# A change to a kernel

A Trainium2 kernel in Tile. Each change is traced through the code before it is run; then its result is given, and at the end why.

## The inputs

From the reference program:

~~~python
kernel_name = 'mk_gnn_resnorm_d2_gnn_r8_f751b6'
~~~

The reference program's inputs, by name, type and shape:

~~~text
x: float32 [6250, 128]
src: int32 [200000]
dst: int32 [200000]
edge_attr_128: float32 [200000, 128]
L0_gnn_Wq: float32 [8, 128, 16]
L0_gnn_Wk: float32 [8, 128, 16]
L0_gnn_Wv: float32 [8, 128, 16]
L0_gnn_Wke: float32 [8, 128, 16]
L0_gnn_Wve: float32 [8, 128, 16]
L0_gnn_gq: float32 [8, 16]
L0_gnn_bq: float32 [8, 16]
L0_gnn_gk: float32 [8, 16]
L0_gnn_bk: float32 [8, 16]
L0_gnn_gv: float32 [8, 16]
L0_gnn_bv: float32 [8, 16]
L0_gnn_gke: float32 [8, 16]
L0_gnn_bke: float32 [8, 16]
L0_gnn_gve: float32 [8, 16]
L0_gnn_bve: float32 [8, 16]
L0_gnn_relk_W: float32 [32, 16]
L0_gnn_relk_b: float32 [16]
L0_gnn_relk_g: float32 [16]
L0_gnn_relk_beta: float32 [16]
L0_gnn_relv_W: float32 [32, 16]
L0_gnn_relv_b: float32 [16]
L0_gnn_relv_g: float32 [16]
L0_gnn_relv_beta: float32 [16]
L0_gnn_z_W: float32 [16, 16]
L0_gnn_z_b: float32 [16]
L0_gnn_z_g: float32 [16]
L0_gnn_z_beta: float32 [16]
L1_gnn_W1: float32 [128, 128]
L1_gnn_b1: float32 [128]
L1_gnn_W2: float32 [128, 128]
L1_gnn_b2: float32 [128]
L1_gnn_W3: float32 [128, 128]
L1_gnn_b3: float32 [128]
~~~

## The kernel

This version passes the check below. Parts that the changes do not touch are left out, as marked.

~~~python
from contextlib import ExitStack
import numpy as np
import concourse.bass as bass
import concourse.tile as tile
from concourse import mybir
from concourse.bass import ds
FT = mybir.dt.float32
BF = mybir.dt.bfloat16
F16 = mybir.dt.float16
I32 = mybir.dt.int32
AF = mybir.ActivationFunctionType
OP = mybir.AluOpType
AX = mybir.AxisListType
PSUM = bass.MemoryType.PSUM
DRAM = bass.MemoryType.DRAM
N, E, H = 6250, 200000, 8
NTL = 49
NP = NTL * 128
NR = 6400
G, T = 56, 28
GE = G and T * 128
EP = G * GE
# ... lines 23 to 27 left out
VEC = ["gq", "bq", "gk", "bk", "gv", "bv", "gke", "bke", "gve", "bve",
       "kg", "kb", "kbeta", "vb", "vg", "vbeta", "b1", "b2", "b3"]
VI = {n: i for i, n in enumerate(VEC)}
class Gnn:
    def __init__(self, ctx, tc, et, xt, x, srcg, dstg, dstr, dstj, dstf, ds0, dge, srcf, wt, vec, blk, rows, wl, cst, out):
        self.ctx, self.tc, self.nc = ctx, tc, tc.nc
        self.et, self.xt, self.x, self.srcg, self.dstg = et, xt, x, srcg, dstg
        self.dstr, self.dstj, self.dstf, self.srcf = dstr, dstj, dstf, srcf
        self.ds0, self.dge = ds0, dge
        self.wt, self.vec, self.blk, self.rows, self.wl, self.cst, self.out = wt, vec, blk, rows, wl, cst, out
        self.run()
    def mark(self, name):
        pass
    def dram(self, name, shape, dt):
        return self.dpool.tile(shape, dt, name=name)
    def run(self):
        ctx, tc, nc = self.ctx, self.tc, self.nc
        self.dpool = ctx.enter_context(tc.tile_pool(name="dram", bufs=1, space=DRAM))
        self.cp = ctx.enter_context(tc.tile_pool(name="cp", bufs=1))
        self.TAB = self.dram("TAB", [NP, 240], FT)
        self.Q3 = self.dram("Q3", [NR, 384], BF)
# ... lines 49 to 66 stand in the diff
        self.fast_l1()
    def slow(self):
        self.sp = self.fp
        self.slow_l0()
        self.slow_l1()
    def consts(self):
        nc, cp = self.nc, self.cp
        self.ident = cp.tile([128, 128], FT, name="ident")
        nc.sync.dma_start(self.ident, self.cst[:, 248:376])
        self.bm8 = cp.tile([128, 8], FT, name="bm8")
        nc.vector.tensor_reduce(self.bm8, self.ident.rearrange("p (h d) -> p h d", d=16), axis=AX.X, op=OP.add)
        self.vc = cp.tile([128, len(VEC)], FT, name="vc")
        nc.scalar.dma_start(self.vc, self.vec)
        self.ones = cp.tile([128, 128], FT, name="ones128")
        nc.gpsimd.memset(self.ones, 1.0)
        self.eps = cp.tile([128, 1], FT, name="eps")
        nc.vector.memset(self.eps, EPS)
        self.pidx_i = cp.tile([128, 1], I32, name="pidx_i")
# ... lines 85 to 87 left out
        ii = cp.tile([128, 128], I32, name="iota_i")
# ... lines 89 to 92 left out
        nc.vector.tensor_scalar(self.par, self.pidx, 64.0, float(NTL), op0=OP.is_ge, op1=OP.mult)
        self.iob = cp.tile([128, 128], BF, name="iob")
        nc.vector.tensor_copy(self.iob, ii)
        self.identb = cp.tile([128, 128], BF, name="identb")
        nc.vector.tensor_copy(self.identb, self.ident)
        nd = self.nd = cp.tile([128, NR // 128], I32, name="nd")
        nc.gpsimd.iota(nd, pattern=[[128, NR // 128]], base=0, channel_multiplier=1)
        nc.sync.dma_start(self.NID.rearrange("(i p) o -> p (i o)", p=128), nd[:, :NTL])
# ... lines 101 to 107 left out
    def weights(self):
# ... lines 109 to 111 left out
        self.nwu = cp.tile([128, 360], FT, name="nwu")
        self.nwt = cp.tile([128, 368], FT, name="nwt")
        self.nct = cp.tile([128, 368], FT, name="nct")
        self.zm = cp.tile([128, 128], FT, name="zm")
        self.zrows = cp.tile([128, 3, 128], FT, name="zrows")
        nc.sync.dma_start(self.zrows, bass.AP(tensor=self.rows.tensor, offset=0, ap=[[0, 128], [128, 3], [1, 128]]))
        self.w123 = cp.tile([128, 3, 128], FT, name="w123")
        nc.sync.dma_start(self.w123, self.wl)
        with tc.tile_pool(name="wp", bufs=1) as wp, tc.tile_pool(name="wps", bufs=6, space=PSUM) as ps:
# ... lines 121 to 125 left out
            WQ, WK, WV, WKE, WVE = range(5)
            hp = wp.tile([128, 248], FT, name="hbpm")
            nc.sync.dma_start(hp, self.cst[:, 0:248])
            HB, PM = hp[:, 0:120], hp[:, 120:248]
            def mm(lhsT, rhs, n, dst):
                p = ps.tile([128, 512], FT, name="wpp")
                nc.tensor.matmul(p[:lhsT.shape[1], :n], lhsT, rhs, start=True, stop=True)
                self.flip = not self.flip
                if self.flip:
                    nc.vector.tensor_copy(dst, p[:lhsT.shape[1], :n])
                else:
                    nc.scalar.copy(dst, p[:lhsT.shape[1], :n])
            def mmw(i, m, n, dst):
# ... lines 139 to 152 stand in the diff
                mm(PM, z[:, :120], 120, m[:, :120])
                mmw(wi, m[:, :120], 120, dst)
            mq = wp.tile([128, 128], FT, name="mq")
            nc.vector.tensor_scalar(mq[:, :120], HB, self.col("kg"), 0.25, op0=OP.mult, op1=OP.mult)
            nc.vector.tensor_scalar(mq[:, 120:128], self.bm8, self.col("kbeta"), 0.25, op0=OP.mult, op1=OP.mult)
            z = wp.tile([128, 128], FT, name="wz", bufs=3)
# ... lines 159 to 170 stand in the diff
            nc.vector.tensor_copy(self.nct, p[:, :368])
            zl = wp.tile([128, 128], FT, name="wzl")
            nc.vector.tensor_scalar(zl[:, :120], HB, self.col("vg"), None, op0=OP.mult)
            nc.vector.tensor_scalar(zl[:, 120:128], self.bm8, self.col("vbeta"), None, op0=OP.mult)
            mm(zl, blk[:, 4, :], 128, self.zm)
    def rsq(self, out, in_, tmp):
# ... lines 177 to 220 stand in the diff
        nc.scalar.copy(outs[0], src)
        nc.gpsimd.tensor_sub(t, src, outs[0])
        nc.scalar.copy(outs[1], t)
        nc.gpsimd.tensor_sub(outs[2], t, outs[1])
    def flags(self):
        tc, nc, cp = self.tc, self.nc, self.cp
        W = EP // 128
        with tc.tile_pool(name="gp", bufs=1) as wk, tc.tile_pool(name="gps", bufs=1, space=PSUM) as ps:
            dt = wk.tile([128, W + 63], I32, name="dt")
            nc.sync.dma_start(dt, bass.AP(tensor=self.dstf.tensor, offset=0, ap=[[W, 128], [1, W + 63]]))
# ... lines 231 to 236 stand in the diff
            nc.vector.scalar_tensor_tensor(jf, dt[:, 0:W], 0.0, dt[:, 1:W + 1], op0=OP.add, op1=OP.is_gt, accum_out=v[:, 0:1])
            L = E - 127 * W
            for k, (p, c0, c1) in enumerate(((128, 0, L), (127, L, W))):
                nc.vector.scalar_tensor_tensor(jf[:p, c0:c1], dt[:p, c0:c1], 0.0, dt[:p, c0 + 63:c1 + 63],
                                               op0=OP.add, op1=OP.is_equal, accum_out=v[:p, 1 + k:2 + k])
            dgf = wk.tile([128, 2, G], FT, name="dgf")
            nc.vector.tensor_copy(dgf, dge)
            sp = wk.tile([128, G], FT, name="sp")
            nc.vector.tensor_sub(sp, dgf[:, 1, :], dgf[:, 0, :])
            nc.vector.tensor_scalar(sp, sp, -127.0, None, op0=OP.add)
            nc.vector.tensor_reduce(v[:, 3:4], sp, axis=AX.X, op=OP.max)
            nc.vector.tensor_reduce(v[:, 4:5], v[:, 0:4], axis=AX.X, op=OP.max)
            pv = ps.tile([1, 128], FT, name="ipv")
            nc.tensor.transpose(pv, v[:, 4:5], self.ident)
            vm = wk.tile([1, 1], FT, name="vm")
            nc.vector.tensor_reduce(vm, pv, axis=AX.X, op=OP.max)
            nc.vector.tensor_scalar(vm, vm, 0.0, None, op0=OP.is_le)
            fl = cp.tile([1, 1], I32, name="fl")
            nc.vector.tensor_copy(fl, vm)
            bgf = wk.tile([128, G], FT, name="bgf")
            self.bgi = cp.tile([128, G], I32, name="bgi")
# ... lines 258 to 344 stand in the diff
            def load(h):
                g, hf = divmod(h, 2)
                eb = EB[h] = w1.tile([128, HT_ * 128], FT, name="eb", bufs=3)
                nc.sync.dma_start(eb, self.et[g, :, hf * HT_ * 128:(hf + 1) * HT_ * 128])
                if hf == 0:
                    si = SI[g] = w1.tile([128, T], I32, name="si", bufs=3)
                    nc.sync.dma_start(si, self.srcg[g * 128:(g + 1) * 128, :])
            def load_g(g):
                oh = OH[g] = w1.tile([128, GE], BF, name="ohT", bufs=3)
                nc.sync.dma_start(oh, bass.AP(tensor=self.DREL.tensor, offset=self.DREL.offset + g * GE, ap=[[0, 128], [1, GE]]))
# ... lines 355 to 358 left out
            def load_q(g):
                qw = QW[g] = wk.tile([128, 384], BF, name="qw")
                nc.sync.dma_start(qw, self.Q3[ds(first(g), 128), :])
            def load_od(g):
                od = ODW[g] = w1.tile([128, 2], FT, name="odw", bufs=3)
                nc.sync.dma_start(od, self.OD[ds(first(g), 128), :])
            def onehot(g, a):
                s = slice(a * GE // 2, (a + 1) * GE // 2)
                nc.vector.tensor_scalar(OH[g][:, s], OH[g][:, s], self.pidx, None, op0=OP.is_equal)
            def u_pair(h, b):
                eb = EB[h]
                part = 0 if b < 4 else 1
                if b in (0, 4):
                    SQ["u", h, part] = w1.tile([128, 8, 240], FT, name="squ", tag="sq", bufs=3)
                sq = SQ["u", h, part]
                o = 2 * b - PARTS[part][0]
                pu = ps.tile([128, 2, 240], FT, name="pu", bufs=2)
                for k in range(2):
                    j = 2 * b + k
                    nc.tensor.matmul(pu[:, k, :], eb[:, j * 128:(j + 1) * 128], self.ewu, start=True, stop=True)
                nc.scalar.activation(sq[:, o:o + 2, :], pu, AF.Square)
            def red(kind, h, part, R):
                t0, t1 = PARTS[part]
                n = t1 - t0
                sq = SQ.pop((kind, h, part))
                if part == 0:
                    R[h] = w1.tile([128, HT_, 16], FT, name="r" + kind, bufs=2 if kind == "u" else 5)
                v = wk.tile([128, 128], FT, name="v", bufs=4)
                nc.vector.tensor_reduce(v[:, :n * 16], sq[:, :n, :].rearrange("p t (h d) -> p (t h) d", d=15), axis=AX.X, op=OP.add)
                self.rsq(R[h][:, t0:t1, :].rearrange("p t h -> p (t h)"), v[:, :n * 16], v[:, :n * 16])
            def t_pair(h, b):
                g, hf = divmod(h, 2)
                eb = EB[h]
                if b == 0:
                    Y[h] = w1.tile([128, HT_, 240], FT, name="y", bufs=5)
                y = Y[h]
                pt = ps.tile([128, 2, 240], FT, name="pt", bufs=2)
                for k in range(2):
                    j = 2 * b + k
                    nc.tensor.matmul(pt[:, k, :], eb[:, j * 128:(j + 1) * 128], self.ewt, start=True, stop=True)
                nc.vector.tensor_mul(y[:, 2 * b:2 * b + 2, :].rearrange("p t (h d) -> p (t h) d", d=15),
                                     pt.rearrange("p t (h d) -> p (t h) d", d=15),
                                     R1[h][:, 2 * b:2 * b + 2, :].rearrange("p t h -> p (t h)").unsqueeze(2).to_broadcast([128, 32, 15]))
                for k in range(2):
                    j = 2 * b + k
                    nc.gpsimd.indirect_dma_start(
                        out=y[:, j, :], out_offset=None, in_=self.TAB[:, :],
                        in_offset=bass.IndirectOffsetOnAxis(ap=SI[g][:, hf * HT_ + j:hf * HT_ + j + 1], axis=0),
                        compute_op=OP.add)
            def y2(h, part, a, n):
                if a == PARTS[part][0]:
                    SQ["y", h, part] = w1.tile([128, 8, 240], FT, name="sqy", tag="sq", bufs=3)
                sq = SQ["y", h, part]
                o = a - PARTS[part][0]
                nc.scalar.activation(sq[:, o:o + n, :], Y[h][:, a:a + n, :], AF.Square)
            def q_quad(h, b):
                g, hf = divmod(h, 2)
                t0 = 4 * b
                n = min(4, HT_ - t0)
                part = b // 2
                if b % 2 == 0:
                    SQ["p", h, part] = w1.tile([128, 8, 120], FT, name="pr", bufs=2)
                    if b == 0:
                        SQ["c", h] = wk.tile([128, HT_, 8], FT, name="cc")
# ... lines 423 to 425 left out
                for k in range(n):
                    j = hf * HT_ + t0 + k
# ... lines 428 to 431 left out
                nc.scalar.copy(SQ["c", h][:, t0:t0 + n, :], pq[:, :n, 120:128])
            def q_red(h, part):
                t0, t1 = PARTS[part]
                pr = SQ.pop(("p", h, part))
                if part == 0:
                    SQ["s", h] = wk.tile([128, HT_, 8], FT, name="s")
                nc.vector.tensor_reduce(SQ["s", h][:, t0:t1, :], hd(pr[:, :t1 - t0, :]), axis=AX.X, op=OP.add)
            def logits(h):
                g, hf = divmod(h, 2)
                s, cc = SQ.pop(("s", h)), SQ.pop(("c", h))
                if hf == 0:
                    QK[g] = w1.tile([128, T, 8], FT, name="qk", bufs=4)
                nc.gpsimd.tensor_mul(s, s, R2[h][:, :, 0:8])
                nc.gpsimd.tensor_add(QK[g][:, hf * HT_:(hf + 1) * HT_, :], s, cc)
                nc.sync.dma_start(QF[h * GE // 2:(h + 1) * GE // 2, :].rearrange("(p j) h -> p (j h)", j=HT_),
                                  QK[g][:, hf * HT_:(hf + 1) * HT_, :].rearrange("p j h -> p (j h)"))
            def lse_a(g):
                od = ODW[g]
                oi = wk.tile([128, 1], I32, name="oi")
                nc.vector.tensor_scalar(oi, od[:, 0:1], float(GE * (g + 1)), None, op0=OP.min)
                run = wk.tile([128, 512], FT, name="run")
                nc.gpsimd.indirect_dma_start(out=run, out_offset=None, in_=QF[:, :],
                                             in_offset=bass.IndirectOffsetOnAxis(ap=oi, axis=0))
                mk = wk.tile([128, 64], FT, name="mk")
                nc.vector.tensor_scalar(mk, self.iota[:, :64], od[:, 1:2], -BIG, op0=OP.is_ge, op1=OP.mult)
                SQ["l", g] = (run, mk)
            def lse_b(g):
                run, mk = SQ.pop(("l", g))
                xm = wk.tile([128, 8, 64], FT, name="xm")
                nc.gpsimd.tensor_add(xm, run.rearrange("p (s h) -> p h s", h=8), mk.unsqueeze(1).to_broadcast([128, 8, 64]))
# ... lines 462 to 464 left out
                nc.vector.tensor_scalar(nm, mx, -1.0, None, op0=OP.mult)
                se = wk.tile([128, 8], FT, name="se")
                for h in range(8):
                    nc.scalar.activation(xm[:, h, :], xm[:, h, :], AF.Exp, bias=nm[:, h:h + 1], accum_out=se[:, h:h + 1])
                nc.scalar.activation(se, se, AF.Ln)
                SQ["se", g] = (se, mx)
            def lse_c(g):
                se, mx = SQ.pop(("se", g))
                nc.vector.tensor_add(se, se, mx)
                l3 = wk.tile([128, 3, 8], BF, name="l3")
# ... lines 475 to 480 left out
            def lse_x(g, hf):
# ... lines 482 to 484 left out
                for j in range(hf * HT_, (hf + 1) * HT_):
                    for m in range(3):
                        nc.tensor.matmul(pl[:, j, :], OH[g][:, j * 128:(j + 1) * 128], L3[g][:, m, :], start=(m == 0), stop=(m == 2))
            def v_m(h):
                g, hf = divmod(h, 2)
                t0 = hf * HT_
                pl = L3["p", g]
                m = M[h] = wk.tile([128, HT_, 128], FT, name="m")
                nc.vector.tensor_sub(m[:, :, 120:128], QK[g][:, t0:t0 + HT_, :], pl[:, t0:t0 + HT_, :])
                wv = wk.tile([128, HT_, 8], FT, name="wv")
                nc.gpsimd.tensor_mul(wv, m[:, :, 120:128], R2[h][:, :, 8:16])
                nc.vector.tensor_mul(hd(m[:, :, 0:120]), hd(Y[h][:, :, 120:240]), wv.unsqueeze(3).to_broadcast([128, HT_, 8, 15]))
            def v_tr(h, b):
                g, hf = divmod(h, 2)
                t0 = 4 * b
                n = min(4, HT_ - t0)
                pE = ps.tile([128, 4, 128], BF, name="pE")
                for k in range(n):
                    j = hf * HT_ + t0 + k
                    nc.tensor.transpose(pE[:, k, :], OH[g][:, j * 128:(j + 1) * 128], self.identb)
                ohE = wk.tile([128, 4, 128], FT, name="ohE", bufs=3)
                nc.scalar.copy(ohE[:, :n, :], pE[:, :n, :])
                M["e", h, b] = ohE
            def v_seg(h, b):
                g, hf = divmod(h, 2)
                t0 = 4 * b
                n = min(4, HT_ - t0)
                ohE = M.pop(("e", h, b))
                if hf == 0 and b == 0:
                    ACC[g] = ps.tile([128, 128], FT, name="acc")
                for k in range(n):
                    j = hf * HT_ + t0 + k
                    nc.tensor.matmul(ACC[g], ohE[:, k, :], M[h][:, t0 + k, :], start=(j == 0), stop=(j == T - 1))
            def v_out(g):
                ag = wk.tile([128, 128], FT, name="agw")
                nc.scalar.copy(ag, ACC.pop(g))
                nc.gpsimd.indirect_dma_start(out=self.AGG[:, :], in_=ag, in_offset=None, compute_op=OP.add,
                                             out_offset=bass.IndirectOffsetOnAxis(ap=self.bgi[:, g:g + 1], axis=0))
            odp = w1.tile([128, NB, 4], FT, name="odp")
            oi2 = w1.tile([128, NB, 2], I32, name="oip")
            nid2 = w1.tile([128, NB, 2], I32, name="nidp")
            sf = self.srcf.rearrange("(a b) -> a b", b=1)
            def slots_start():
                nc.gpsimd.memset(odp, 0.0)
                ov = self.OD.rearrange("(q two) o -> q (two o)", two=2)
                nc.sync.dma_start(odp[:, :NB - 1, :], ov[0:3072, :].rearrange("(k p) o -> p k o", p=128))
                nc.sync.dma_start(odp[:64, NB - 1, :], ov[3072:3136, :])
                nc.scalar.copy(oi2, odp[:, :, 0:4:2])
                nc.gpsimd.iota(nid2, pattern=[[256, NB], [1, 2]], base=0, channel_multiplier=2)
            def slots(k):
                sh = [128, 2, 64]
                sr = wk.tile(sh, I32, name="sr")
                for q in range(2):
                    nc.gpsimd.indirect_dma_start(out=sr[:, q, :], out_offset=None, in_=sf,
                                                 in_offset=bass.IndirectOffsetOnAxis(ap=oi2[:, k, q:q + 1], axis=0))
                t1 = wk.tile(sh, FT, name="sl1", bufs=1)
                ti = wk.tile(sh, I32, name="sl2", bufs=1)
                nc.vector.tensor_tensor(t1, self.iota[:, :64].unsqueeze(1).to_broadcast(sh),
                                        odp[:, k, 1:4:2].unsqueeze(2).to_broadcast(sh), op=OP.is_ge)
                nc.vector.scalar_tensor_tensor(ti, t1, 12800.0, sr, op0=OP.mult, op1=OP.max)
                nc.scalar.copy(ti[:, :, 63:64], nid2[:, k, :].unsqueeze(2))
                li = wk.tile([128, 2, 128], I32, name="sl3", bufs=1)
# ... lines 547 to 549 left out
                lb = wk.tile([128, 2, 128], BF, name="sl4", bufs=1)
                nc.scalar.copy(lb, li)
                pT = ps.tile([128, 2, 128], BF, name="slT", tag="pE", bufs=1)
                for q in range(2):
                    nc.tensor.transpose(pT[:, q, :], lb[:, q, :], self.identb)
                l2 = wk.tile([128, 2, 128, 2], BF, name="sl5", bufs=1)
                for q, b in ((0, 0.0), (1, self.par)):
                    nc.scalar.activation(l2[:, q], pT[:, q, :].unsqueeze(2).to_broadcast([128, 128, 2]), AF.Identity, bias=b)
                nc.sync.dma_start(self.LH[:, :, k * 128:(k + 1) * 128, :], l2)
            def lists():
                self.lists = [self.fp.tile([128, 2, 256, 2], BF, name=f"lh{c}") for c in range(2)]
                for c in range(2):
                    nc.sync.dma_start(self.lists[c], self.LH[:, :, c * 256:(c + 1) * 256, :])
# ... lines 563 to 571 stand in the diff
                    ev.append((key, len(ev), fn, a))
                if 0 <= k + 3 - 1 < NH and k + 2 >= 2:
                    at(0.0, load, k + 2)
                if 0 <= k + 1 < NH:
                    for b in range(7):
                        at((b + 0.5) / 7, u_pair, k + 1, b)
                    at(0.70, red, "u", k + 1, 0, R1)
                    at(1.02, red, "u", k + 1, 1, R1)
                if 0 <= k < NH:
                    for b in range(7):
# ... lines 582 to 587 left out
                if 0 <= k - 1 < NH:
                    h = k - 1
                    at(0.08, y2, h, 0, 0, 4)
                    at(0.20, y2, h, 0, 4, 4)
                    at(0.36, red, "y", h, 0, R2)
                    at(0.40, y2, h, 1, 8, 3)
                    at(0.50, y2, h, 1, 11, 3)
                    at(0.66, red, "y", h, 1, R2)
                    for b in range(4):
                        at(0.15 + 0.2 * b, q_quad, h, b)
# ... lines 598 to 611 stand in the diff
                    at(0.3, lists)
                if k == 7:
                    at(0.3, self.scales, wk, ps)
                if k >= 8 and k % 4 == 0 and k // 4 - 2 < NB:
                    at(0.3, slots, k // 4 - 2)
                if k % 2 == 1 and 0 <= (k - 3) // 2 < G:
                    at(0.8, load_od, (k - 3) // 2)
                if k % 2 == 0 and 0 <= k // 2 - 2 < G:
                    g = k // 2 - 2
# ... lines 621 to 634 left out
                for _, _, fn, a in sorted(ev, key=lambda e: e[:2]):
                    self.mark(f'{fn.__name__}{a[:2]}')
                    fn(*a)
    CH = [(c * 512, 512) for c in range(12)] + [(6144, 128)]
    def fast_l1(self):
        nc, tc = self.nc, self.tc
        self.A = [self.dram(f"A{c}", [128, NTL, w], F16) for c, (_, w) in enumerate(self.CH)]
        self.X1 = self.dram("X1", [128, NP], FT)
        self.P1 = self.dram("P1", [128, NP], FT)
        with ExitStack() as c:
            w1 = self.w1 = c.enter_context(tc.tile_pool(name="f1", bufs=1, reuse_waits="tile"))
            w2 = c.enter_context(tc.tile_pool(name="f2", bufs=1, side="right", reuse_waits="tile"))
            hp = [w1.tile([128, NTL, 2, 128], F16, name="hpa"), w2.tile([128, NTL, 2, 128], F16, name="hpb")]
            self.pre = {}
            self.pre = {tag: self.t512(tag) for tag in ("ag", "xr")}
            with tc.tile_pool(name="bw", bufs=2, reuse_waits="tile") as wk, \
                    tc.tile_pool(name="bps", bufs=2, space=PSUM, reuse_waits="tile") as ps:
                self.wk, self.ps = wk, ps
                self.layer1(hp)
            with tc.tile_pool(name="gw", bufs=2, reuse_waits="tile") as wk, \
                    tc.tile_pool(name="gps", bufs=2, space=PSUM, reuse_waits="tile") as ps:
                self.wk, self.ps = wk, ps
                hp.append(w1.tile([128, NTL, 2, 128], F16, name="hpa"))
                self.layer23(hp)
    def scales(self, wk, ps):
# ... lines 660 to 665 left out
        pn = ps.tile([128, 384], FT, name="pnw", tag="pE", bufs=1)
        nc.tensor.matmul(pn, self.ones, w2, start=True, stop=True)
# ... lines 668 to 671 left out
        nc.vector.tensor_scalar(sc, sc, 2048.0, None, op0=OP.mult)
        nc.gpsimd.tensor_mul(self.ws.rearrange("p l f -> p (l f)"), wf, sc)
        pi = ps.tile([128, 3, 128], FT, name="piw", tag="pE", bufs=1)
# ... lines 675 to 677 left out
    def hphase(self, l, c, xs, hp):
        nc, ps = self.nc, self.ps
# ... lines 680 to 684 left out
        nc.scalar.copy(hp[:, t0:t0 + nt, 0, :], ph[:, :nt, :])
        nc.vector.tensor_sub(hp[:, t0:t0 + nt, 1, :], ph[:, :nt, :], hp[:, t0:t0 + nt, 0, :])
    def t512(self, tag):
        if tag in self.pre:
            return self.pre.pop(tag)
        return (self.w1 if tag in ("ag", "xr") else self.wk).tile([128, 512], FT, name=tag, tag=tag, bufs=4)
    def isq_row(self, c):
        n0, w = self.CH[c]
        t = self.t512("isr")
        self.nc.sync.dma_start(t[:, :w], bass.AP(tensor=self.ISQ.tensor, offset=self.ISQ.offset + n0, ap=[[0, 128], [1, w]]))
        return t
    def finish(self, c, hp):
        nc, wk, ps = self.nc, self.wk, self.ps
        n0, w = self.CH[c]
        B = w // 128
        rows = slice(n0, n0 + w)
# ... lines 701 to 704 left out
        def row(k):
            return self.zrows[:, k:k + 1, :].to_broadcast([128, B, 128])
        ag, xr = tl("ag"), tl("xr")
        nc.sync.dma_start(ag, self.AGG[rows, :].rearrange("(b p) f -> p b f", p=128))
        nc.sync.dma_start(xr, self.x[rows, :].rearrange("(b p) f -> p b f", p=128))
        nc.gpsimd.tensor_add(xr, xr, row(2))
        yield
        pT = ps.tile([128, 4, 128], FT, name="pT", tag="po", bufs=2)
        for i in range(B):
            nc.tensor.transpose(pT[:, i, :], ag[:, i, :], self.ident)
        at = tl("at2")
        nc.scalar.copy(at, pT[:, :B, :])
        yield
        pz = ps.tile([128, 4, 128], FT, name="pz", tag="po", bufs=2)
        for i in range(B):
            nc.tensor.matmul(pz[:, i, :], self.ones[0:1, :], self.zrows[0:1, 0, :], start=True, stop=False)
# ... lines 721 to 724 left out
        nc.vector.tensor_reduce(s, hd(z), axis=AX.X, op=OP.add)
        nc.vector.tensor_scalar(s, s, -1.0 / 16, None, op0=OP.mult)
        yield
        nc.gpsimd.tensor_add(hd(z), hd(z), s.unsqueeze(2).to_broadcast([128, B * 8, 16]))
# ... lines 729 to 731 left out
        nc.vector.tensor_reduce(v, hd(ag), axis=AX.X, op=OP.add)
        self.rsq(v, v, v)
        nc.vector.tensor_mul(hd(z), hd(z), v.unsqueeze(2).to_broadcast([128, B * 8, 16]))
# ... lines 735 to 739 left out
        nc.vector.tensor_reduce(m, z, axis=AX.X, op=OP.add)
        nc.vector.tensor_scalar(m, m, -1.0 / 128, None, op0=OP.mult)
        nc.vector.tensor_add(z, z, m.unsqueeze(2).to_broadcast([128, B, 128]))
# ... lines 743 to 745 left out
        nc.vector.tensor_reduce(v, ag, axis=AX.X, op=OP.add)
# ... lines 747 to 749 left out
        nc.vector.tensor_mul(o, z, v.unsqueeze(2).to_broadcast([128, B, 128]))
# ... lines 751 to 754 left out
        nc.scalar.copy(at, pX[:, :B, :])
# ... lines 756 to 761 left out
    def ln_act(self, x, out, B):
        nc, wk = self.nc, self.wk
        m = wk.tile([128, 4], FT, name="lm")
        v = wk.tile([128, 4], FT, name="lv")
        for i in range(B):
            nc.scalar.activation(out[:, i, :], x[:, i, :], AF.Copy, scale=-1.0 / 128, accum_out=m[:, i:i + 1])
        for i in range(B):
            nc.scalar.activation(out[:, i, :], x[:, i, :], AF.Square, bias=m[:, i:i + 1], accum_out=v[:, i:i + 1])
# ... lines 770 to 774 left out
    def layer1(self, hp):
        nc, tc, wk, ps, w1 = self.nc, self.tc, self.wk, self.ps, self.w1
        HALF = [(n0 + d, min(256, w - d), c, d) for c, (n0, w) in enumerate(self.CH) for d in range(0, w, 256)]
        io49 = w1.tile([128, 98], BF, name="io49")
        nc.scalar.copy(io49, self.iota[:, :98])
        LHC, AT, PO = dict(enumerate(self.lists)), {}, {}
        def at_tile(k):
            return wk.tile([128, NTL, 256], F16, name=f"atk{k % 3}", bufs=1)
        def pair_tile(tag, m):
            return wk.tile([128, PB, m], BF, name=tag)
        pre = {"at": at_tile(0), "ol": pair_tile("ol", 128), "oh": pair_tile("oh", 98)}
        def mm(k, part):
# ... lines 787 to 791 left out
            for t in part:
                for q in range(2):
                    nc.tensor.matmul(PO[c][:, d:d + w], hp[0][:, t, q, :], AT[k][:, t, :w],
                                     start=(t == 0 and q == 0), stop=(t == NTL - 1 and q == 1))
        def lists(c):
            n0, w = self.CH[c]
            LHC[c] = wk.tile([128, 2, 256, 2], BF, name="lhc")
            nc.sync.dma_start(LHC[c][:, :, :w // 2, :], self.LH[:, :, n0 // 2:(n0 + w) // 2, :])
        def build(k, mid):
# ... lines 801 to 805 left out
            at = AT[k] = pre.pop("at", None) or at_tile(k)
            np_ = w // 2
            nb = -(-np_ // PB)
            for b in range(nb):
                n = min(PB, np_ - b * PB)
                p0 = d // 2 + b * PB
                ol = pre.pop("ol", None) or pair_tile("ol", 128)
                oh = pre.pop("oh", None) or pair_tile("oh", 98)
                for o, io, q, m in ((ol, self.iob, 0, 64), (oh, io49, 1, 49)):
                    if q == 0:
                        nc.vector.tensor_tensor(o[:, :n, :].rearrange("p n (m t) -> p n m t", t=2),
                                                io.rearrange("p (m t) -> p m t", t=2).unsqueeze(1).to_broadcast([128, n, m, 2]),
                                                lh[:, 0, p0:p0 + n, :].unsqueeze(2).to_broadcast([128, n, m, 2]), op=OP.is_equal)
                    else:
                        nc.vector.tensor_tensor(o[:, :n, :].rearrange("p n (m t) -> p n m t", t=2),
                                                io.rearrange("p (m t) -> p m t", t=2).unsqueeze(1).to_broadcast([128, n, m, 2]),
                                                lh[:, 1, p0:p0 + n, :].unsqueeze(2).to_broadcast([128, n, m, 2]), op=OP.is_equal)
                for b2 in range(0, n, 8):
                    pA = ps.tile([128, 2, 512], FT, name="pA")
                    for i in range(8):
                        nc.tensor.matmul(pA[:, i // 4, (i % 4) * 98:(i % 4) * 98 + 98], ol[:, b2 + i, :], oh[:, b2 + i, :],
                                         start=True, stop=True)
                    col = 2 * (b * PB + b2)
                    nc.scalar.copy(at[:, :, col:col + 16].rearrange("p h (q n) -> p q n h", q=2),
# ... lines 830 to 835 left out
        T_ = list(range(NTL))
        self.finish_all(hp[0])
        for k in range(len(HALF) + LAG):
            def mid(b, nb):
                mm(k - LAG, T_[NTL * b // nb:NTL * (b + 1) // nb])
            if k < LAG:
                with tc.high_priority(offset=HP):
                    build(k, mid)
            elif k < len(HALF):
# ... lines 845 to 847 left out
            if k >= LAG:
                n0, w, c, d = HALF[k - LAG]
                if d + w == self.CH[c][1]:
                    self.post(0, c, PO.pop(c), hp[1])
# ... lines 852 to 858 left out
    def post(self, l, c, po, hp):
        self.mark(f"post{l},{c}")
        nc, wk, ps = self.nc, self.wk, self.ps
# ... lines 862 to 868 left out
        nc.vector.scalar_tensor_tensor(c1[:, :w], po[:, :w], self.iv[:, l:l + 1], isr[:, :w], op0=OP.mult, op1=OP.mult)
# ... lines 870 to 883 left out
        sq = self.t512("ag")
# ... lines 885 to 904 left out
        nc, wk, ps = self.nc, self.wk, self.ps
# ... lines 906 to 918 left out
    def ranges(self):
        tc, nc = self.tc, self.nc
        self.LH = self.dram("LH", [2, NTL], I32)
        with tc.tile_pool(name="rp", bufs=1) as wk, tc.tile_pool(name="rps", bufs=1, space=PSUM) as ps:
# ... lines 923 to 962 left out
    def slow_l0(self):
# ... lines 964 to 969 left out
        zt = self.sp.tile([128, 8], FT, name="zt8")
# ... lines 971 to 973 left out
        with tc.tile_pool(name="s1", bufs=2) as wk, tc.tile_pool(name="s1p", bufs=2, space=PSUM) as ps:
            with tc.For_i(0, G) as g:
# ... lines 976 to 983 left out
                for j in range(T):
# ... lines 985 to 991 left out
                    pu = ps.tile([128, 512], FT, name="pu")
                    nc.tensor.matmul(pu[:, :240], e, self.ewu, start=True, stop=True)
                    nc.tensor.matmul(pu[:, 256:496], e, self.ewt, start=True, stop=True)
                    sq = wk.tile([128, 240], FT, name="sq")
                    nc.scalar.activation(sq, pu[:, :240], AF.Square)
                    v = wk.tile([128, 2, 16], FT, name="v")
                    lt = wk.tile([128, 16], FT, name="lt")
# ... lines 999 to 1007 left out
                    lt2 = wk.tile([128, 16], FT, name="lt")
# ... lines 1009 to 1023 left out
        with tc.tile_pool(name="s2", bufs=2) as wk, tc.tile_pool(name="s2a", bufs=1) as w1, \
                tc.tile_pool(name="s2p", bufs=1, space=PSUM) as ps:
# ... lines 1026 to 1075 left out
        with tc.tile_pool(name="s3", bufs=2) as wk:
# ... lines 1077 to 1102 left out
    def slow_sum(self, fill, dest, src):
        tc, nc = self.tc, self.nc
        with tc.tile_pool(name="ss", bufs=2) as wk, tc.tile_pool(name="ssa", bufs=1) as w1, \
                tc.tile_pool(name="ssp", bufs=1, space=PSUM) as ps:
# ... lines 1107 to 1149 left out
    def finish_batch(self, wk, ps, b, out):
        nc, B = self.nc, 7
        rows = slice(b * B * 128, (b + 1) * B * 128)
# ... lines 1153 to 1156 left out
        pT = ps.tile([128, 8, 128], FT, name="pT")
        for i in range(B):
            nc.tensor.transpose(pT[:, i, :], ag[:, i, :], self.ident)
        at = wk.tile([128, B, 128], FT, name="at")
# ... lines 1161 to 1181 left out
    def slow_l1(self):
# ... lines 1183 to 1187 left out
        with tc.tile_pool(name="fp", bufs=2) as wk, tc.tile_pool(name="fps", bufs=1, space=PSUM) as ps:
# ... lines 1189 to 1194 left out
        nc.sync.dma_start(brow, bass.AP(tensor=self.rows.tensor, offset=3 * 128, ap=[[0, 128], [128, 3], [1, 128]]))
        B = 7
        for l in range(3):
            src = self.x1 if l == 0 else xg
            with tc.tile_pool(name="lp", bufs=2) as wk, tc.tile_pool(name="lps", bufs=2, space=PSUM) as ps:
                for b in range(NTL // B):
                    pT = ps.tile([128, 8, 128], FT, name="pT")
                    for i in range(B):
                        nc.tensor.transpose(pT[:, i, :], src[:, b * B + i, :], self.ident)
                    at = wk.tile([128, B, 128], FT, name="at")
# ... lines 1205 to 1218 left out
            with tc.tile_pool(name="lq", bufs=2) as wk:
                for b in range(NTL // B):
                    rows = slice(b * B * 128, (b + 1) * B * 128)
# ... lines 1222 to 1229 left out
                    if l < 2:
                        sq = wk.tile([128, B, 128], FT, name="sq")
# ... lines 1232 to 1249 left out
def layout(inp):
# ... lines 1251 to 1261 left out
    src, dst = a("src"), a("dst")
    sp, dp = pad(src, EP, 0), pad(dst, EP, N)
# ... lines 1264 to 1274 left out
    def t8(v):
        return np.tile(v, 8)
# ... lines 1277 to 1285 left out
    wk, wv = a(L + "relk_W"), a(L + "relv_W")
# ... lines 1287 to 1314 left out
~~~

## The check

Each version is built for the chip and then run in the instruction-level simulator with its race detector on. The run must end, and the outputs must be finite and agree with the reference within bounds. A version can fail by a data race, a semaphore race, a deadlock, NaN or inf, wrong values, a read of memory that it has not written, or a refusal by the build. The simulator fills memory that was never written with NaN and refuses most reads of bytes that still belong to an earlier tile. Tile gives a tile its slot at its first write; tiles of one tag take their slots in the order in which the code first writes them, while other ready work may be reordered; a deadlock over slots is found when the kernel is built. The race detector takes semaphore waits and drains, with what follows from them, as order. Queue order serves between TensorE's matmuls and transposes, except in the row-tile case below; on another engine it does not order a compute instruction's write after an earlier compute instruction's read, whatever the distance. It also counts as data races, when nothing orders them, two engines on one PSUM bank and 32-partition quadrant, reads included; two matmuls from different row tiles of one tiling mode into one bank and quadrant; and two Pool instructions in which different Q7 cores both read or both write the same 16 partitions, the cores being counted from each operand's start partition. A wait on an engine's compute instruction covers its earlier compute instructions. Most reads of SBUF or PSUM bytes last written under another tensor's name are refused, padding included.

## Change 1, to the kernel above

~~~diff
--- before.py
+++ after.py
@@ -49,18 +49,18 @@
         self.AGG = self.dram("AGG", [NR, 128], FT)
         self.NID = self.dram("NID", [NP, 1], I32)
         self.DEG = self.dram("DEG", [NR, 1], FT)
+        self.QF = self.dram("QF", [EP + 128, 8], FT)
         self.exp_ln_table()
         fast = self.flags()
         self.weights()
         with tc.If(fast > 0) as cmp:
-            self.tables(self.drel, self.fast)
+            self.tables(self.index, self.fast)
         with cmp.Else():
-            self.tables(lambda: None, self.slow)
+            self.tables(lambda c, ps: [], self.slow)
     def tables(self, pre, rest):
         with ExitStack() as c:
             self.fp = c.enter_context(self.tc.tile_pool(name="fastc", bufs=1))
-            pre()
-            self.nodes()
+            self.nodes(pre)
             rest()
     def fast(self):
         self.fast_l0()
@@ -139,14 +139,13 @@
                 mm(wt[:, i, :], m, n, dst)
             mmw(WKE, HB, 120, self.ewu[:, 0:120])
             mmw(WVE, HB, 120, self.ewu[:, 120:240])
-            mmw(WQ, HB, 120, self.nwu[:, 0:120])
-            mmw(WK, HB, 120, self.nwu[:, 120:240])
-            mmw(WV, HB, 120, self.nwu[:, 240:360])
+            for i, wi in enumerate((WK, WV, WQ)):
+                mmw(wi, HB, 120, self.nwu[:, 120 * i:120 * i + 120])
             y = wp.tile([128, 4, 120], FT, name="wy")
             for i in range(4):
                 mm(blk[:, i, :], HB, 120, y[:, i, :])
             for yi, g, wi, dst in ((0, "gke", WKE, self.ewt[:, 0:120]), (2, "gve", WVE, self.ewt[:, 120:240]),
-                                   (1, "gk", WK, self.nwt[:, 128:248]), (3, "gv", WV, self.nwt[:, 248:368])):
+                                   (1, "gk", WK, self.nwt[:, 0:120]), (3, "gv", WV, self.nwt[:, 120:240])):
                 z = wp.tile([128, 128], FT, name="wz", bufs=3)
                 m = wp.tile([128, 128], FT, name="wm", bufs=3)
                 nc.vector.tensor_scalar(z[:, :120], y[:, yi, :], self.col(g), None, op0=OP.mult)
@@ -159,12 +158,12 @@
             m = wp.tile([128, 128], FT, name="wm", bufs=3)
             nc.vector.tensor_scalar(z, mq, self.col("gq"), None, op0=OP.mult)
             mm(PM, z, 128, m)
-            mmw(WQ, m, 128, self.nwt[:, 0:128])
+            mmw(WQ, m, 128, self.nwt[:, 240:368])
             def bc(n):
                 return self.col(n).to_broadcast([128, 128])
             p = ps.tile([128, 512], FT, name="wpp")
-            nc.tensor.matmul(p[:, 0:128], bc("bq"), mq, start=True, stop=True)
-            for o, b1, y1, b2, y2, b3 in ((128, "bk", 1, "bke", 0, "kb"), (248, "bv", 3, "bve", 2, "vb")):
+            nc.tensor.matmul(p[:, 240:368], bc("bq"), mq, start=True, stop=True)
+            for o, b1, y1, b2, y2, b3 in ((0, "bk", 1, "bke", 0, "kb"), (120, "bv", 3, "bve", 2, "vb")):
                 nc.tensor.matmul(p[:, o:o + 120], bc(b1), y[:, y1, :], start=True, stop=False)
                 nc.tensor.matmul(p[:, o:o + 120], bc(b2), y[:, y2, :], start=False, stop=False)
                 nc.tensor.matmul(p[:, o:o + 120], bc(b3), HB, start=False, stop=True)
@@ -177,44 +176,61 @@
         nc = self.nc
         nc.scalar.activation(tmp, in_, AF.Ln, bias=self.eps, scale=1.0 / 16)
         nc.scalar.activation(out, tmp, AF.Exp, scale=-0.5)
-    def nodes(self):
+    def nodes(self, index):
         tc, nc = self.tc, self.nc
         B = 7
-        with tc.tile_pool(name="np", bufs=2) as wk, tc.tile_pool(name="nps", bufs=2, space=PSUM) as ps:
-            zt = wk.tile([128, 384], BF, name="zt")
-            nc.vector.memset(zt, 0.0)
-            nc.sync.dma_start(self.Q3[NP:NR, :], zt)
-            for b in range(NTL // B):
-                xb = wk.tile([128, B * 128], FT, name="xb")
+        NBT = NTL // B
+        with ExitStack() as c:
+            wk = c.enter_context(tc.tile_pool(name="np", bufs=2, reuse_waits="tile"))
+            ps = c.enter_context(tc.tile_pool(name="nps", bufs=3, space=PSUM, reuse_waits="tile"))
+            steps = index(c, ps)
+            zt = wk.tile([128, 384], BF, name="zt", bufs=1)
+            nc.gpsimd.memset(zt, 0.0)
+            nc.scalar.dma_start(self.Q3[NP:NR, :], zt)
+            XB, R = {}, {}
+            def load(b):
+                xb = XB[b] = wk.tile([128, B * 128], FT, name="xb", bufs=3)
                 nc.sync.dma_start(xb, self.xt[:, b * B * 128:(b + 1) * B * 128])
+            def u(b):
                 sq = wk.tile([128, B, 360], FT, name="sq")
                 for i in range(B):
                     pu = ps.tile([128, 512], FT, name="pu")
-                    nc.tensor.matmul(pu[:, :360], xb[:, i * 128:(i + 1) * 128], self.nwu, start=True, stop=True)
+                    nc.tensor.matmul(pu[:, :360], XB[b][:, i * 128:(i + 1) * 128], self.nwu, start=True, stop=True)
                     nc.scalar.activation(sq[:, i, :], pu[:, :360], AF.Square)
                 var = wk.tile([128, B * 24], FT, name="var")
                 nc.vector.tensor_reduce(var, sq.rearrange("p b (h d) -> p (b h) d", d=15), axis=AX.X, op=OP.add)
-                r = wk.tile([128, B, 24], FT, name="r")
-                lt = wk.tile([128, B * 24], FT, name="lt")
-                self.rsq(r.rearrange("p b h -> p (b h)"), var, lt)
+                r = R[b] = wk.tile([128, B, 24], FT, name="r")
+                self.rsq(r.rearrange("p b h -> p (b h)"), var, var)
+            def t(b):
+                xb, r = XB.pop(b), R.pop(b)
                 res = wk.tile([128, B, 368], FT, name="res")
                 for i in range(B):
                     pt = ps.tile([128, 512], FT, name="pt")
                     nc.tensor.matmul(pt[:, :368], xb[:, i * 128:(i + 1) * 128], self.nwt, start=True, stop=True)
-                    nc.vector.tensor_mul(res[:, i, 0:120].rearrange("p (h d) -> p h d", d=15),
-                                         pt[:, 0:120].rearrange("p (h d) -> p h d", d=15),
-                                         r[:, i, 0:8].unsqueeze(2).to_broadcast([128, 8, 15]))
-                    nc.vector.tensor_mul(res[:, i, 120:128], pt[:, 120:128], r[:, i, 0:8])
-                    nc.vector.tensor_mul(res[:, i, 128:368].rearrange("p (h d) -> p h d", d=15),
-                                         pt[:, 128:368].rearrange("p (h d) -> p h d", d=15),
-                                         r[:, i, 8:24].unsqueeze(2).to_broadcast([128, 16, 15]))
-                nc.gpsimd.tensor_add(res, res, self.nct.unsqueeze(1).to_broadcast([128, B, 368]))
+                    nc.vector.tensor_mul(res[:, i, 0:360].rearrange("p (h d) -> p h d", d=15),
+                                         pt[:, 0:360].rearrange("p (h d) -> p h d", d=15),
+                                         r[:, i, :].unsqueeze(2).to_broadcast([128, 24, 15]))
+                    nc.vector.tensor_mul(res[:, i, 360:368], pt[:, 360:368], r[:, i, 16:24])
+                cc = self.nct.unsqueeze(1).to_broadcast([128, B, 368])
+                nc.gpsimd.tensor_add(res[:, :, 0:240], res[:, :, 0:240], cc[:, :, 0:240])
+                nc.vector.tensor_add(res[:, :, 240:368], res[:, :, 240:368], cc[:, :, 240:368])
+                rows = slice(b * B * 128, (b + 1) * B * 128)
+                nc.sync.dma_start(self.TAB[rows, :].rearrange("(b p) f -> p b f", p=128), res[:, :, 0:240])
                 q3 = wk.tile([128, B, 3, 128], BF, name="q3")
-                self.split3(wk, [q3[:, :, k, :] for k in range(3)], res[:, :, 0:128], [128, B, 128])
-                rows = slice(b * B * 128, (b + 1) * B * 128)
-                nc.sync.dma_start(self.TAB[rows, :].rearrange("(b p) f -> p b f", p=128), res[:, :, 128:368])
+                self.split3(wk, [q3[:, :, k, :] for k in range(3)], res[:, :, 240:368], [128, B, 128])
                 nc.sync.dma_start(self.Q3[rows, :].rearrange("(b p) f -> p b f", p=128),
                                   q3.rearrange("p b k f -> p b (k f)"))
+            load(0)
+            load(1)
+            for b in range(NBT + 1):
+                if b + 2 < NBT:
+                    load(b + 2)
+                if b < NBT:
+                    u(b)
+                for fn in steps[b::NBT + 1]:
+                    fn()
+                if b:
+                    t(b - 1)
     def split3(self, wk, outs, src, shape):
         nc = self.nc
         t = wk.tile(shape, FT, name="spl")
@@ -231,6 +247,12 @@
             dge = wk.tile([128, 2, G], I32, name="dgei")
             nc.scalar.dma_start(dge, bass.AP(tensor=self.dge.tensor, offset=0, ap=[[0, 128], [G, 2], [1, G]]))
             self.consts()
+            z = wk.tile([128, 1600], FT, name="mz")
+            nc.gpsimd.memset(z, 0.0)
+            nc.scalar.dma_start(self.QF[EP:EP + 128, :], z[:, 0:8])
+            av = self.AGG.rearrange("(p a) b -> p (a b)", p=128)
+            for a in range(0, NR, 1600):
+                nc.scalar.dma_start(av[:, a:a + 1600], z)
             v = wk.tile([128, 5], FT, name="viol")
             nc.vector.memset(v, 0.0)
             jf = wk.tile([128, W], FT, name="jf")
@@ -258,87 +280,79 @@
             nc.vector.tensor_scalar(bgf, dgf[:, 0, :], self.pidx, None, op0=OP.add)
             nc.vector.tensor_copy(self.bgi, bgf)
         return nc.values_load(fl[0:1, 0:1], min_val=0, max_val=1, skip_runtime_bounds_check_because="a comparison's result")
-    def drel(self):
+    def index(self, c, ps):
         tc, nc = self.tc, self.nc
+        NC = NR // 128
         self.OFF = self.dram("OFF", [NR + 128], FT)
         self.OD = self.dram("OD", [NR, 2], FT)
         self.ISQ = self.dram("ISQ", [NR], FT)
         self.DREL = self.dram("DREL", [G, GE], BF)
-        with tc.tile_pool(name="dp", bufs=1, reuse_waits="tile") as wk:
-            dj = wk.tile([G, GE], I32, name="dj")
-            nc.scalar.dma_start(dj, self.dstj)
-            dr = wk.tile([G, GE], BF, name="drb")
+        wk = c.enter_context(tc.tile_pool(name="ip", bufs=1, reuse_waits="tile"))
+        st = wk.tile([128, 448], I32, name="st")
+        nc.scalar.dma_start(st, bass.AP(tensor=self.ds0.tensor, offset=0, ap=[[0, 128], [1, 448]]))
+        dj = wk.tile([G, GE], I32, name="dj")
+        nc.scalar.dma_start(dj, self.dstj)
+        dr = wk.tile([G, GE], BF, name="drb")
+        stf = wk.tile([128, 448], FT, name="stf")
+        ones = wk.tile([128, 448], FT, name="ones448")
+        nc.gpsimd.memset(ones, 1.0)
+        tail = wk.tile([1, 128], FT, name="tail")
+        nc.gpsimd.memset(tail, float(EP))
+        ndf, ndh, cnt, jb, cnt2 = (wk.tile([128, NC], FT, name=n) for n in ("ndf", "ndh", "cnt", "jb", "cnt2"))
+        jbi = wk.tile([128, NC], I32, name="jbi")
+        d448 = self.dstf[0:EP].rearrange("(a b) -> a b", b=448)
+        def start():
+            nc.scalar.copy(stf, st)
+            nc.scalar.copy(ndf, self.nd)
+            nc.vector.tensor_scalar(ndh, ndf, -0.5, None, op0=OP.add)
             d0 = wk.tile([G, 1], FT, name="d0")
             nc.vector.tensor_copy(d0, dj[:, 0:1])
             nc.vector.tensor_scalar(dr, dj, d0, None, op0=OP.subtract)
             nc.scalar.dma_start(self.DREL, dr)
-    def index(self, f, v, ps):
-        nc = self.nc
-        NC = NR // 128
-        st, jbi = v[:, 0:448], v[:, 448:448 + NC]
-        stf, ones, jk = (f[:, k * 448:(k + 1) * 448] for k in range(3))
-        ndf, cnt, jb, cnt2 = (f[:, 1344 + k * 64:1344 + k * 64 + NC] for k in range(4))
-        od = f[:NC, 1600:1856].rearrange("p (a b) -> p a b", b=2)
-        offT, nxt, dg = (f[:NC, 1856 + k * 128:1984 + k * 128] for k in range(3))
-        tail = f[0:1, 2240:2368]
-        d448 = self.dstf[0:EP].rearrange("(a b) -> a b", b=448)
-        def start():
-            nc.scalar.dma_start(st, bass.AP(tensor=self.ds0.tensor, offset=0, ap=[[0, 128], [1, 448]]))
-            nc.gpsimd.memset(ones, 1.0)
-            nc.gpsimd.memset(tail, float(EP))
-            nc.scalar.copy(stf, st)
-            nc.scalar.copy(ndf, self.nd)
+        def less(src, i, out):
+            jk = wk.tile([128, 448], FT, name="jk")
+            nc.vector.scalar_tensor_tensor(jk, src, ndf[:, i:i + 1], ones, op0=OP.is_lt, op1=OP.mult, accum_out=out[:, i:i + 1])
         def level1(i0, i1):
             for i in range(i0, i1):
-                nc.vector.scalar_tensor_tensor(jk, stf, ndf[:, i:i + 1], ones, op0=OP.is_lt, op1=OP.mult,
-                                               accum_out=cnt[:, i:i + 1])
+                less(stf, i, cnt)
             nc.vector.tensor_scalar(jb[:, i0:i1], cnt[:, i0:i1], -1.0, 0.0, op0=OP.add, op1=OP.max)
             nc.vector.tensor_copy(jbi[:, i0:i1], jb[:, i0:i1])
         def level2(i0, i1):
             for i in range(i0, i1):
-                o = 500 + 448 * (i % 6)
-                rw = v[:, o:o + 448]
+                rw = wk.tile([128, 448], I32, name="rw", bufs=4)
                 nc.gpsimd.indirect_dma_start(out=rw, out_offset=None, in_=d448,
                                              in_offset=bass.IndirectOffsetOnAxis(ap=jbi[:, i:i + 1], axis=0))
-                nc.vector.scalar_tensor_tensor(jk, rw, ndf[:, i:i + 1], ones, op0=OP.is_lt, op1=OP.mult,
-                                               accum_out=cnt2[:, i:i + 1])
+                less(rw, i, cnt2)
         def end():
             nc.vector.scalar_tensor_tensor(cnt, jb, 448.0, cnt2, op0=OP.mult, op1=OP.add)
-            pT = ps.tile([NC, 128], FT, name="ipT", tag="pE", bufs=1)
+            pT = ps.tile([NC, 128], FT, name="ipT", bufs=1)
             nc.tensor.transpose(pT, cnt, self.ident)
+            od = wk.tile([NC, 128, 2], FT, name="od")
+            offT, nxt, dg = (wk.tile([NC, 128], FT, name=n) for n in ("offT", "nxt", "dgT"))
             nc.scalar.copy(offT, pT)
             nc.scalar.copy(od[:, :, 0], pT)
-            nc.sync.dma_start(self.OFF[0:NR].rearrange("(a b) -> a b", b=128), offT)
-            nc.sync.dma_start(self.OFF[NR:NR + 128].rearrange("(a b) -> a b", b=128), tail)
-            nc.sync.dma_start(nxt, self.OFF[1:NR + 1].rearrange("(a b) -> a b", b=128))
+            nc.scalar.dma_start(self.OFF[0:NR].rearrange("(a b) -> a b", b=128), offT)
+            nc.scalar.dma_start(self.OFF[NR:NR + 128].rearrange("(a b) -> a b", b=128), tail)
+            nc.scalar.dma_start(nxt, self.OFF[1:NR + 1].rearrange("(a b) -> a b", b=128))
             nc.gpsimd.tensor_sub(dg, nxt, offT)
-            nc.scalar.copy(od[:, :, 1], dg)
-            nc.sync.dma_start(self.OD.rearrange("(a b) o -> a (b o)", b=128), od.rearrange("a b o -> a (b o)"))
+            nc.gpsimd.tensor_copy(od[:, :, 1], dg)
+            nc.gpsimd.dma_start(self.OD.rearrange("(a b) o -> a (b o)", b=128), od.rearrange("a b o -> a (b o)"))
             nc.scalar.activation(dg, dg, AF.Ln, bias=1.0)
             nc.scalar.activation(dg, dg, AF.Exp, scale=-0.5)
-            nc.sync.dma_start(self.ISQ.rearrange("(a b) -> a b", b=128), dg)
-        return start, level1, level2, end
+            nc.scalar.dma_start(self.ISQ.rearrange("(a b) -> a b", b=128), dg)
+        start()
+        return [lambda i=i: level1(i, i + 10) for i in range(0, NC, 10)] + \
+            [lambda: None] * 3 + [lambda i=i: level2(i, min(i + 7, NC)) for i in range(0, NC, 7)] + [end]
     def fast_l0(self):
         tc, nc = self.tc, self.nc
         HT_ = T // 2
         PARTS = ((0, 8), (8, 14))
-        QF = self.dram("QF", [EP + 128, 8], FT)
+        QF = self.QF
         self.LH = self.dram("LH2", [128, 2, NB * 128, 2], BF)
         with ExitStack() as c:
             wk = c.enter_context(tc.tile_pool(name="lw", bufs=2))
             w1 = c.enter_context(tc.tile_pool(name="lw1", bufs=1))
             ps = c.enter_context(tc.tile_pool(name="lps", bufs=1, space=PSUM))
-            z = w1.tile([128, 1920], FT, name="mz", tag="sq", bufs=3)
-            nc.gpsimd.memset(z, 0.0)
-            q = (EP + 128) * 8 // 128
-            qv = QF.rearrange("(p a) b -> p (a b)", p=128)
-            for a in range(0, q, 1920):
-                n = min(1920, q - a)
-                nc.sync.dma_start(qv[:, a:a + n], z[:, :n])
-            av = self.AGG.rearrange("(p a) b -> p (a b)", p=128)
-            for a in range(0, NR, 1920):
-                n = min(1920, NR - a)
-                nc.sync.dma_start(av[:, a:a + n], z[:, :n])
             EB, SI, OH, QW, ODW, Y, R1, R2, QK, SQ, L3, M, ACC = ({} for _ in range(13))
             def hd(ap):
                 return ap.rearrange("p t (h d) -> p t h d", d=15)
@@ -563,9 +577,6 @@
             NH = 2 * G
             load(0)
             load(1)
-            ix_start, ix1, ix2, ix_end = self.index(w1.tile([128, HT_ * 240], FT, name="ixf", tag="y", bufs=5),
-                                                    w1.tile([128, HT_ * 240], I32, name="ixi", tag="y", bufs=5), ps)
-            ix_start()
             for k in range(-1, NH + 5):
                 ev = []
                 def at(key, fn, *a):
@@ -598,14 +609,6 @@
                     at(0.45, q_red, h, 0)
                     at(0.90, q_red, h, 1)
                     at(0.97, logits, h)
-                if k < 3:
-                    for i in range(5):
-                        if k == -1:
-                            at(0.2 * i, ix1, 10 * i, 10 * i + 10)
-                        elif k < 2:
-                            at(0.2 * i, ix2, 25 * k + 5 * i, 25 * k + 5 * i + 5)
-                    if k == 2:
-                        at(-0.01, ix_end)
                 if k == 5:
                     at(0.5, slots_start)
                 if k == NH - 4:
~~~

### Trace

1. The hunks, in order.
   - QF becomes a DRAM tile made before the branch. `tables` passes `pre` into `nodes`.
   - The columns of `nwu`, `nwt` and `nct` go from Q,K,V to K,V,Q.
   - `nodes` is pipelined as `load`, `u` and `t`, with `xb` bufs=3, PSUM bufs=3, and `steps[b::NBT + 1]` run inside the loop.
   - `flags` zeroes QF's last 128 rows and AGG from `z` [128,1600].
   - `drel` is folded into `index`, with real tiles in pool "ip" and a PSUM tile `ipT`. It returns a list of steps.
   - `fast_l0` loses both zero fills, the `index` call, and the `ix1`, `ix2` and `ix_end` events.

2. QF was zeroed whole before, and now only rows EP to EP+127 are. Can `lse_a` read a row that no one has written? It gathers 64 rows from `min(off, GE*(g+1))`, with GE = 3584, so the last row reached is at most 3584(g+1)+63. `g = k // 2 - 2` on even k gives k = 2g+4 for that block, though the `lse_a` event itself is in lines left out. `logits(h)` runs at k = h+1, so `logits(2g+2)` runs at k = 2g+3 and writes 1792 rows past 3584(g+1). For g = 55 the start is at most EP = 200704, and the zeroed tail covers through EP+127. On the printed lines every row has a writer.

3. AGG viewed as `"(p a) b -> p (a b)"` is [128, 6400]. The starts 0, 1600, 3200 and 4800 cover it exactly. The memset of `z` precedes its DMAs, and `z[:, 0:8]` matches [128,8]. Covered.

4. Do the permuted columns agree?
   - `nwu` holds K at 0, V at 120 and Q at 240, so the 24 columns of `r` are K, V, Q.
   - `nwt` holds K 0:120, V 120:240 and Q 240:368.
   - `res[:, i, 0:360]` takes all 24 scales, and 360:368 takes `r[:, i, 16:24]`, which is Q's.
   - `nct` has bk at 0, bv at 120 and bq at 240.
   - TAB takes 0:240 and Q3 takes 240:368, as K,V and Q were before.

   The bq group finishes before the next `start=True`. By the Trainium skill's page on PSUM, that flag clears bits and leaves data, so 240:368 survives.

5. Capacity in `nodes`: `pu` three banks, `pt` three and `ipT` one make seven of eight. The "np" tiles come to about 73 KB and "ip" to about 40 KB, far from a limit together.

6. Could the three `xb` slots deadlock? At b = 1, `load(3)` needs the slot of xb0, whose last reader is in `t(0)`, later in the same trip. `t(0)` needs xb0, r0, a `res` slot and a `pt` slot, none of which waits on `load(3)`. `u(1)` uses xb1. The load is held while other ready work goes ahead, so there is no cycle. The last load is `load(6)` at b = 4, waiting on `t(3)` in that trip, by the same rule. For `r` with two slots, `u(2)` comes after `t(0)`.

7. `self.rsq(..., var, var)` runs Ln in place and then Exp, both ScalarE over equal access patterns, with Tile placing the waits. The GpSimd add on `res` 0:240 and the VectorE add on 240:368 touch disjoint columns. The GpSimd operands begin at partition 0, so each Q7 core stays on its own partitions.

8. In what order do the index steps run? The list is `[lambda i=i: level1(i, i + 10) for i in range(0, NC, 10)]`, then `[lambda: None] * 3`, then `level2` over `range(0, NC, 7)`, then `[end]`. NC = 6400/128 = 50.
   - `level1` starts are 0, 10, 20, 30, 40: five entries, indices 0 to 4.
   - The empty steps are indices 5 to 7.
   - `level2` starts are 0, 7, 14, 21, 28, 35, 42, 49: eight entries, indices 8 to 15.
   - `end` is index 16, so the list has 17 entries.

   The consumer is `for fn in steps[b::NBT + 1]`, with NBT = 49/7 = 7 and a stride of 8.
   - Trip b = 0 takes indices 0, 8 and 16: `level1(0,10)`, `level2(0,7)`, `end()`.
   - Trip b = 1 takes 1 and 9: `level1(10,20)`, `level2(7,14)`.
   - Trip b = 4 takes 4 and 12: `level1(40,50)`, `level2(28,35)`.
   - Trip b = 7 takes 7 and 15: an empty step and `level2(49,50)`.

   The `level2` steps find their `jbi` columns ready: in trip 1, columns 7 to 13 come from `level1(0,10)` and `level1(10,20)`. The suspicion is about `end` alone.

9. What has been written when `end` is traced in trip 0? `nc.vector.scalar_tensor_tensor(cnt, jb, 448.0, cnt2, ...)` reads all 50 columns of `jb` and `cnt2`. By then `jb` has columns 0 to 9 and `cnt2` columns 0 to 6. `jb[:, 10:50]` and `cnt2[:, 7:50]` have had no write in this pool. Neither tile has a memset; only `ones` and `tail` do. Could scheduling place the later steps first? Tile keeps dependences in trace order: the later accumulator writes to `cnt2` come after this read as write-after-read, and `level1(10,20)` rewriting `cnt` is held behind it too. No reordering supplies the values.

10. What follows: the sum goes through the transpose into `offT`, `od`, OFF, OD and ISQ, and `end` never runs again. OD and ISQ feed `load_od`, `slots_start` and `isq_row`. The first event is the VectorE read of unwritten bytes, on every schedule that takes the fast branch. If the simulator let it through, the fill would appear as NaN further on.

11. Remaining places: `rw` has four slots, each written by its gather before `less` reads it. `jk` is written before reuse. `od[:, :, 0]` and `od[:, :, 1]` fill `od` before its DMA. The old event `if k == 2: at(-0.01, ix_end)` had put `ix_end` after every `ix2`; nothing in the new stride does.

12. Weighing: QF coverage and the `xb` slots close. The step order does not: stride 8 puts index 16 in trip 0, ahead of most producers. The forecast is a read of never-written SBUF in `end`, certain once the fast path runs. NaN on the way is the same fault reported later.

Verdict before the run: it reads memory that it has not written, or goes out of bounds (chance of passing: 3 in 100).

### Result

The version read memory that it had not written, or went out of bounds.

~~~text
RuntimeError: Attempt to read data for sbuf tensor jb_289 (id: 63) accessed memory that's partially uninitialized
~~~

## Trying a fix

Steps 8 and 9 found this fault: `jb_289` is the tile `jb`, which `end()` reads over 50 columns when only 0 to 9 are written. Index 16 must move to 23, last in trip 7; seven empty steps supply that.

~~~diff
--- before.py
+++ after.py
@@ -343,5 +343,6 @@
         start()
         return [lambda i=i: level1(i, i + 10) for i in range(0, NC, 10)] + \
-            [lambda: None] * 3 + [lambda i=i: level2(i, min(i + 7, NC)) for i in range(0, NC, 7)] + [end]
+            [lambda: None] * 3 + [lambda i=i: level2(i, min(i + 7, NC)) for i in range(0, NC, 7)] + \
+            [lambda: None] * 7 + [end]
     def fast_l0(self):
         tc, nc = self.tc, self.nc
~~~

Trip 7 now takes indices 7, 15 and 23: an empty step, `level2(49, 50)` and `end()`, so every column of `jb` and `cnt2` is written before the sum. No tile or bank is added. The remaining risk was hidden by the early stop: QF without its whole zero fill, whose gathered rows must all have writers, and the new order of queues. The printed lines show those rows covered, so a pass is likelier than not. Chance of passing: 83 in 100.

The patched version passed the check.

The pass confirms that `end` in trip 7 follows every write to `jb` and `cnt2`, and that QF with only its tail zeroed is not refused; other hunks were not tested alone, and the patched version was not run on a chip. The patch cures the fault and keeps the pipelining. It gives up only the early place of `end`, and depends on a count: calling the last step after the loop would not.

## Why change 1 failed

The check decides: a VectorE read of SBUF never written is refused, and a write traced after that read cannot supply it. The order comes from the code. Before the change, the events of k = -1, 0 and 1 filled all 50 columns, and `ix_end` came at k = 2. A chip would be harmed too: `end` runs once, so OFF, OD and ISQ would be built from whatever the unwritten columns held (not run).

The trace in hindsight. The forecast before the change's run was right, by the real cause; steps 8 and 9 decided it, and the message bears out step 9's answer on reordering. Step 2, on QF, and the fix's sentence that the printed lines show those rows covered both rest partly on the left-out `lse_a` event; the failing run did not reach it, and the pass of the patched version, which keeps the zeroed tail alone, agrees with both. Step 10's later NaN path was not run. The trace named no second fault, and none showed.

To carry over. When a list of dependent steps is dealt out over loop trips by a strided slice, write out which indices each trip runs and check that each step, the final one included, comes after every producer of what it reads.
